# A change to a kernel

A Trainium2 kernel in raw Bass. Each change is traced through the code before it is run; then its result is given, and at the end why.

## The inputs

The reference program's inputs, by name, type and shape:

~~~text
x: float32 [4, 512, 256]
ctx_768: float32 [4, 64, 192]
L0_xattn_Wq: float32 [256, 256]
L0_xattn_bq: float32 [256]
L0_xattn_Wk: float32 [192, 256]
L0_xattn_bk: float32 [256]
L0_xattn_Wv: float32 [192, 256]
L0_xattn_bv: float32 [256]
L0_xattn_Wo: float32 [256, 256]
L0_xattn_bo: float32 [256]
L0_xattn_ln_g: float32 [256]
L0_xattn_ln_b: float32 [256]
L0_xattn_W1: float32 [256, 1024]
L0_xattn_b1: float32 [1024]
L0_xattn_W2: float32 [1024, 256]
L0_xattn_b2: float32 [256]
L1_xattn_Wq1: float32 [256, 1024]
L1_xattn_Wk1: float32 [256, 1024]
L1_xattn_Wv1: float32 [256, 1024]
L1_xattn_Wo1: float32 [1024, 256]
L1_xattn_bo1: float32 [256]
L1_xattn_Wq2: float32 [256, 1024]
L1_xattn_Wk2: float32 [192, 1024]
L1_xattn_Wv2: float32 [192, 1024]
L1_xattn_Wo2: float32 [1024, 256]
L1_xattn_bo2: float32 [256]
L1_xattn_Wp: float32 [256, 2048]
L1_xattn_bp: float32 [2048]
L1_xattn_Wf: float32 [1024, 256]
L1_xattn_bf: float32 [256]
L1_xattn_g1: float32 [256]
L1_xattn_b1: float32 [256]
L1_xattn_g2: float32 [256]
L1_xattn_b2: float32 [256]
L1_xattn_g3: float32 [256]
L1_xattn_b3: float32 [256]
L2_xattn_pre_w1: float32 [192, 256]
L2_xattn_pre_w2: float32 [256, 256]
L2_xattn_norm_w: float32 [4, 256]
L2_xattn_in_proj_w: float32 [4, 1024, 256]
L2_xattn_conv_w: float32 [4, 512, 4]
L2_xattn_conv_b: float32 [4, 512]
L2_xattn_x_proj_w: float32 [4, 48, 512]
L2_xattn_dt_proj_w: float32 [4, 512, 16]
L2_xattn_dt_proj_b: float32 [4, 512]
L2_xattn_A_log: float32 [4, 512, 16]
L2_xattn_D_param: float32 [4, 512]
L2_xattn_out_proj_w: float32 [4, 256, 512]
L2_xattn_final_norm_w: float32 [256]
L3_xattn_ln1_g: float32 [256]
L3_xattn_ln1_b: float32 [256]
L3_xattn_ln2_g: float32 [256]
L3_xattn_ln2_b: float32 [256]
L3_xattn_ln3_g: float32 [256]
L3_xattn_ln3_b: float32 [256]
L3_xattn_sa_wq: float32 [256, 256]
L3_xattn_sa_bq: float32 [256]
L3_xattn_sa_wk: float32 [256, 256]
L3_xattn_sa_bk: float32 [256]
L3_xattn_sa_wv: float32 [256, 256]
L3_xattn_sa_bv: float32 [256]
L3_xattn_sa_wo: float32 [256, 256]
L3_xattn_sa_bo: float32 [256]
L3_xattn_ca_wq: float32 [256, 256]
L3_xattn_ca_bq: float32 [256]
L3_xattn_ca_wk: float32 [256, 192]
L3_xattn_ca_bk: float32 [256]
L3_xattn_ca_wv: float32 [256, 192]
L3_xattn_ca_bv: float32 [256]
L3_xattn_ca_wo: float32 [256, 256]
L3_xattn_ca_bo: float32 [256]
L3_xattn_mlp_w1: float32 [1024, 256]
L3_xattn_mlp_b1: float32 [1024]
L3_xattn_mlp_w2: float32 [256, 1024]
L3_xattn_mlp_b2: float32 [256]
~~~

## The kernel

This version passes the check below. Parts that the changes do not touch are left out, as marked.

~~~python
import numpy as np
from contextlib import ExitStack
import concourse.bass as bass
from concourse import mybir
F32 = mybir.dt.float32
ALU = mybir.AluOpType
ACT = mybir.ActivationFunctionType
AX = mybir.AxisListType
P = 128
B = 4
T = 512
D = 256
H = 16
KEYS = 64
# ... lines 15 to 18 left out
ND = D // P
EPS = 1e-5
L = 4
DI = 512
NE = DI // P
DS = 16
DR = 16
S2 = KEYS + T
NX = DR + 2 * DS
BANK = 512
CHUNKS = [(0, 256), (256, 512), (768, 512), (1280, 512), (1792, 512)]
NI = len(CHUNKS)
ITEMS = L * NI
# ... lines 32 to 37 stand in the diff
C_M64 = C_MV + 32
C_PAR = C_M64 + 2
C_END = C_PAR + 2
def columns(*parts):
    at, out = 0, {}
# ... lines 43 to 59 left out
V2, V2N = columns(("norm", 2), ("cw", NE * 4), ("cb", NE), ("dtb", NE), ("D", NE), ("A", NE * DS))
# ... lines 61 to 66 left out
def width(g):
    return CHUNKS[g % NI][1]
def layer_of(g):
    return g // NI
def last_of(g):
    return g % NI == NI - 1
# ... lines 73 to 78 stand in the diff
    return list(range(width(g) // P // 2, width(g) // P))
class Steps:
    def __init__(self, sem, known):
        self.sem, self.known, self.n, self.names = sem, known, 0, {}
    def step(self, name=None):
        self.n += 1
        if name is not None:
            assert name not in self.names, name
            self.names[name] = self.n
        return 1
    def at(self, name):
        return self.known.get(name, 1)
class Program:
    def __init__(self, sems, known):
        self.pe, self.act, self.dve, self.pool = (
            Steps(s, known.get(n, {})) for s, n in zip(sems, ("pe", "act", "dve", "pool")))
        self.where = {}
        self.known_where = known.get("where", {})
    def bank_of(self, job):
        return self.known_where.get(job, 0)
    def result(self):
        return {"pe": self.pe.names, "act": self.act.names, "dve": self.dve.names,
                "pool": self.pool.names, "where": self.where}
class Ring:
    def __init__(self, prog, view, slots):
        self.prog, self.view, self.slots, self.i, self.last = prog, view, slots, 0, [None] * len(slots)
    def take(self, job, steps, emptied):
        k = self.i % len(self.slots)
        self.i += 1
        freed, self.last[k] = self.last[k], (steps.sem, steps.at(emptied))
        self.prog.where[job] = self.slots[k]
        return self.view(self.slots[k]), freed
# ... lines 111 to 114 left out
        for k, (heads, half, g, _) in enumerate(blocks):
# ... lines 116 to 133 left out
def build(nc, known, x_in, ctx_in, cst_in, w0_in, w1a_in, w1b_in, v0_in, w2_in, v2_in, w3_in, v3_in, out):
    found = {}
    stack = ExitStack()
    with stack:
        sem = lambda name: stack.enter_context(nc.semaphore(name))
        pe_done, act_done, dve_done, pool_done = (sem(n) for n in ("pe_done", "act_done", "dve_done", "pool_done"))
        engine_sems = (pe_done, act_done, dve_done, pool_done)
        const_loaded, w0_loaded, w1a_loaded, w1b_loaded, w3_loaded = (
            sem(n) for n in ("const_loaded", "w0_loaded", "w1a_loaded", "w1b_loaded", "w3_loaded"))
        x_loaded, x_stored, layer_loaded = sem("x_loaded"), sem("x_stored"), sem("layer_loaded")
# ... lines 144 to 146 left out
        cst = stack.enter_context(nc.sbuf_tensor("cst", [P, C_END], F32))
        ident = cst[:, C_IDENT:C_IDENT + P]
        mean_w = cst[:, C_MEAN:C_MEAN + P]
        def bank(i):
            return psum[:, i * BANK:(i + 1) * BANK]
        def wide(i):
            return psum[:, i * BANK:i * BANK + S2]
        def end_of_block():
            for s in per_block:
                nc.sync.sem_clear(s)
# ... lines 157 to 166 stand in the diff
                self.rs = sb("rs", [P, T])
                self.eps = sb("eps", [P, 1])
                self.ln = sb("ln", [P, ND, T])
                self.pr = sb("pr", [P, 6, T])
# ... lines 171 to 174 left out
                self.mx = sb("mx", [P, 4, H // 2])
# ... lines 176 to 181 stand in the diff
                    b, emptied = self.lin.take(f"{name} {j}", of, f"{name} {j} out")
# ... lines 183 to 188 left out
            def full(self, job):
                return bank(self.prog.bank_of(job))
# ... lines 191 to 446 left out
            def act_self(self, act, name, plan):
                p = self.prog
                for i in range(plan.n + 2):
                    if i < plan.n:
                        for u in (2 * i, 2 * i + 1):
# ... lines 452 to 456 left out
                            nc.scalar.activation(self.pr[:, u % 6, :], self.full(f"{name} s {u}"), ACT.Exp,
                                                 bias=self.nm[:, u % 8:u % 8 + 1],
# ... lines 459 to 476 left out
        with ExitStack() as mem:
            def sb(name, shape):
                return mem.enter_context(nc.sbuf_tensor(f"a_{name}", shape, F32))
# ... lines 480 to 485 left out
            p2 = sb("p2", [P, 2, KEYS])
# ... lines 487 to 493 stand in the diff
                return v0[:, V0[name]:V0[name] + n]
# ... lines 495 to 505 left out
            with nc.Block() as block:
                @block.sync
                def _(sp):
                    sp.dma_start(cst[:, :], cst_in).then_inc(const_loaded, 16)
                    sp.dma_start(v0[:, :], v0_in).then_inc(const_loaded, 16)
                    sp.dma_start(w0[:, :], w0_in).then_inc(w0_loaded, 16)
                @block.gpsimd
                def _(pool):
                    nc.gpsimd.memset(st.eps[:, :], EPS).then_inc(pool_done, 1)
                    pool.wait_ge(pool_done, 1)
            end_of_block()
# ... lines 517 to 523 stand in the diff
                        sp.dma_start(x[:, :, :], x_in[b].rearrange("p (k t) -> p k t", k=ND)).then_inc(x_loaded, 16)
                        sp.dma_start(cx[:, :, :], ctx_in[b].rearrange("p (k t) -> p k t", k=2)).then_inc(x_loaded, 16)
                        h_out = hs[b].rearrange("p (k t) -> p k t", k=ND)
                        sp.wait_ge(act_done, pr.act.at("pre2 out"))
                        sp.dma_start(h_out[:, :, 0:KEYS], p2[:, :, :]).then_inc(x_stored, 16)
                        sp.wait_ge(dve_done, pr.dve.at("l1 down 1 out"))
                        sp.dma_start(h_out[:, :, KEYS:S2], x[:, :, :]).then_inc(x_stored, 16)
                        sp.wait_ge(x_stored, 32)
                    @block.tensor
                    def _(pe):
# ... lines 534 to 759 left out
                    def _(pool):
                        st.pool_cross(pool, "x0")
                        st.pool_self(pool, "s1", plan1)
                        st.pool_cross(pool, "x2")
                found["a"] = pr.result()
                end_of_block()
        with ExitStack() as mem:
            def sb(name, shape):
                return mem.enter_context(nc.sbuf_tensor(f"m_{name}", shape, F32))
            b_written, b_loaded_0, b_loaded_1, wb_loaded = (
                sem(n) for n in ("b_written", "b_loaded_0", "b_loaded_1", "wb_loaded"))
            b_loaded = (b_loaded_0, b_loaded_1)
# ... lines 772 to 788 stand in the diff
            db = sb("db", [P, 4, BANK])
            hh = sb("hh", [P, 2, NE, BANK])
            kept = sb("kept", [P, DS, NE])
            yt, yp = sb("yt", [P, 2, 2, DI]), sb("yp", [P, 2, DI])
            ys = sb("ys", [P, 2, DI])
            yg = sb("yg", [P, NE, BANK])
# ... lines 795 to 801 stand in the diff
            def vec2(g, name, i):
                return va[:, layer_of(g) % 2, V2[name] + i:V2[name] + i + 1]
            pr = Program(engine_sems, known.get("m", {}))
            sides = Ring(pr, bank, list(SIDES))
            turn_d, turn_p = Ring(pr, bank, [TURN_D]), Ring(pr, bank, [TURN_P])
            units = [(g, n, e) for g in range(ITEMS) for n in range(DS) for e in range(NE)]
# ... lines 808 to 817 stand in the diff
                return next((i for i in range(g - 1, -1, -1) if k < len(tiles_p(i))), None)
            def neighbours(g):
                return (g - 1 if g else None), (g + 1 if g + 1 < ITEMS else None)
            with nc.Block() as block:
# ... lines 822 to 829 stand in the diff
                def _(sp):
# ... lines 831 to 836 stand in the diff
                            i, j = divmod(at - 2, 4)
                            sp.wait_ge(pool_done, pr.pool.at(f"{i} db {4 * j + 3} {NE - 1}"))
                        w = width(g)
                        sp.dma_start(bb[:, at % 2, :, 0:w],
                                     rows[g % 2][4 * c:4 * c + 4, 0:w].unsqueeze(0).to_broadcast([P, 4, w]))\
                            .then_inc(b_loaded[at % 2], 16)
                    for i in range(B):
                        sp.dma_start(h[:, :, i * S2:(i + 1) * S2], hs[i].rearrange("p (k t) -> p k t", k=ND))\
                            .then_inc(x_loaded, 16)
# ... lines 846 to 867 stand in the diff
                            .then_inc(x_stored, 16)
# ... lines 869 to 874 stand in the diff
                def _(pe):
                    def product(job, of, emptied, pairs, first, end, w, m=P):
                        if first == 0:
                            _, freed = sides.take(job, of, emptied)
                            if freed:
                                pe.wait_ge(*freed)
# ... lines 881 to 886 left out
                    def in_proj(g, j):
                        w = width(g)
                        if j == 0:
                            pe.wait_ge(dve_done, pr.dve.at(f"{g} xn"))
                            pe.wait_ge(layer_loaded, 32 * (layer_of(g) + 1))
# ... lines 892 to 915 stand in the diff
                            pe.wait_ge(act_done, pr.act.at(f"{g} xi"))
# ... lines 917 to 925 left out
                    def turn_rows(g):
                        s, freed = sides.take(f"{g} bc", pr.dve, f"{g} bc out")
# ... lines 928 to 933 left out
                    def y_back(g, e):
                        s, freed = sides.take(f"{g} yf {e}", pr.dve, f"{g} yd {e}")
# ... lines 936 to 953 left out
                    def side(q, post, pre):
                        if pre is not None:
                            if q == VAR:
                                pe.wait_ge(act_done, pr.act.at(f"{pre} squares"))
                                product(f"{pre} var", pr.dve, f"{pre} xn",
                                        [(mean_w, sq[:, j, 0:width(pre)]) for j in range(ND)], 0, ND, width(pre))
                            for j in range(NE):
                                if q == IN[j]:
# ... lines 962 to 971 stand in the diff
                                x_proj(pre, 2 * (q - XD))
                            if q == BCT:
# ... lines 974 to 984 stand in the diff
                            s, freed = turn_d.take(f"{g} ht {n} {t}", pr.dve, f"{g} y {n} {t}")
                        else:
                            s, freed = turn_p.take(f"{g} ht {n} {t}", pr.act, f"{g} ys {n} {t}")
                        if t == 0:
                            pe.wait_ge(dve_done, pr.dve.at(f"{g} scan {n} {NE - 1}"))
                        if freed:
                            pe.wait_ge(*freed)
# ... lines 992 to 994 left out
                    def add(g, n, k):
# ... lines 996 to 1027 left out
                    for q in range(NE * DS):
                        side(q, ITEMS - 1, None)
                @block.scalar
                def _(act):
                    def decay(u):
# ... lines 1033 to 1039 stand in the diff
                                act.wait_ge(pool_done, pr.pool.at(f"rates {layer_of(g)}"))
                        if u >= len(DECAY):
                            i, m, f = units[u - len(DECAY)]
                            act.wait_ge(dve_done, pr.dve.at(f"{i} scan {m} {f}"))
                        nc.scalar.activation(bank(DECAY[u % len(DECAY)])[:, 0:w], dt[:, g % 2, e, 0:w], ACT.Exp,
                                             scale=am[:, layer_of(g) % 2, e * DS + n:e * DS + n + 1])\
                            .then_inc(act_done, pr.act.step(f"{g} da {n} {e}"))
                    def scaled(g, n, k):
# ... lines 1048 to 1053 left out
                        nc.scalar.activation(ys[:, k, :], bank(TURN_P), ACT.Identity,
                                             scale=bc[:, g % 2, t, DR + DS + n:DR + DS + n + 1], bias=0.0)\
# ... lines 1056 to 1062 left out
                    def side(q, post, pre):
                        if post is not None:
                            for k in range(len(tiles_p(post))):
                                if q == 4 + 2 * k:
                                    act.wait_ge(pe_done, pr.pe.at(f"{post} sum {LAST} {k}"))
                                    if post:
                                        act.wait_ge(pe_done, pr.pe.at(f"{post - 1} yf {NE - 1}"))
                                    nc.scalar.activation(yp[:, k, :], bank(SUMS[k]), ACT.Copy)\
                                        .then_inc(act_done, pr.act.step(f"{post} sum {k} out"))
                        if pre is not None:
                            prepare(q, pre, width(pre))
                    def prepare(q, g, w):
# ... lines 1075 to 1081 stand in the diff
                                nc.scalar.activation(sq[:, j, 0:w], h[:, j, at:at + w], ACT.Square)\
                                    .then_inc(act_done, pr.act.step(f"{g} squares" if j else None))
                        if q == VAR + 1:
                            act.wait_ge(pe_done, pr.pe.at(f"{g} var"))
# ... lines 1086 to 1089 left out
                            nc.scalar.activation(s, s, ACT.Exp, scale=-0.5)\
                                .then_inc(act_done, pr.act.step(f"{g} rstd"))
# ... lines 1092 to 1100 stand in the diff
                                nc.scalar.activation(xi[:, g % 2, j, 0:w], full(f"{g} conv {j}")[:, 0:w], ACT.Identity,
                                                     bias=vec2(g, "cb", j))\
# ... lines 1103 to 1136 stand in the diff
                                .then_inc(act_done, pr.act.step(f"{g} xi"))
                        if q == XD + 2:
# ... lines 1139 to 1176 left out
                @block.vector
                def _(dve):
                    def side(q, post, pre):
# ... lines 1180 to 1186 stand in the diff
                                    dve.wait_ge(pe_done, pr.pe.at(f"{post} yf {e}"))
                                    nc.vector.scalar_tensor_tensor(yg[:, e, 0:w], xi[:, post % 2, e, 0:w],
# ... lines 1189 to 1195 stand in the diff
                        if pre is not None:
                            prepare(q, pre, width(pre))
                    def prepare(q, g, w):
                        at = start_of(g)
                        for k in range(ND):
                            if q == VAR + 2 + k:
                                dve.wait_ge(act_done, pr.act.at(f"{g} rstd"))
                                if k == 0:
                                    dve.wait_ge(layer_loaded, 32 * (layer_of(g) + 1))
                                    if g:
                                        dve.wait_ge(pe_done, pr.pe.at(f"{g - 1} in {2 * NE - 1}"))
                                nc.vector.scalar_tensor_tensor(xn[:, k, 0:w], h[:, k, at:at + w], vec2(g, "norm", k),
                                                               full(f"{g} var")[:, 0:w], ALU.mult, ALU.mult)\
                                    .then_inc(dve_done, pr.dve.step(f"{g} xn" if k else None))
                        if q == BCT + 1:
                            n = w // P
                            dve.wait_ge(pe_done, pr.pe.at(f"{g} bc"))
# ... lines 1213 to 1236 stand in the diff
                        dve.wait_ge(pool_done, pr.pool.at(f"{g} db {n} {e}"))
# ... lines 1238 to 1249 left out
                    def add(g, n, t):
# ... lines 1251 to 1277 left out
                def _(pool):
                    def state_input(u):
# ... lines 1280 to 1283 left out
                        if n == 0:
                            pool.wait_ge(pool_done, pr.pool.at(f"{g} u {e}"))
# ... lines 1286 to 1288 left out
                        nc.gpsimd.tensor_tensor(db[:, u % 4, 0:w], us[:, g % 2, e, 0:w], bb[:, at % 2, n % 4, 0:w],
                                                ALU.mult).then_inc(pool_done, pr.pool.step(f"{g} db {n} {e}"))
                    def rates(layer):
# ... lines 1292 to 1319 stand in the diff
                        if pre is not None:
# ... lines 1321 to 1346 stand in the diff
                                .then_inc(pool_done, pr.pool.step(f"{g} cut"))
# ... lines 1348 to 1361 left out
        with ExitStack() as mem:
            def sb(name, shape):
                return mem.enter_context(nc.sbuf_tensor(f"c_{name}", shape, F32))
# ... lines 1365 to 1375 left out
            st = Dense("c", sb, 4)
# ... lines 1377 to 1383 stand in the diff
                return v3[:, V3[name]:V3[name] + n]
            with nc.Block() as block:
                @block.sync
                def _(sp):
                    sp.dma_start(v3[:, :], v3_in).then_inc(w3_loaded, 16)
                    sp.dma_start(w3[:, :], w3_in).then_inc(w3_loaded, 16)
                @block.gpsimd
                def _(pool):
                    nc.gpsimd.memset(st.eps[:, :], EPS).then_inc(pool_done, 1)
# ... lines 1393 to 1399 stand in the diff
                        sp.dma_start(x[:, :, :], hs[b].rearrange("p (k t) -> p k t", k=ND)[:, :, KEYS:S2])\
                            .then_inc(x_loaded, 16)
                        sp.dma_start(cx[:, :, :], ctx_in[b].rearrange("p (k t) -> p k t", k=2)).then_inc(x_loaded, 16)
                        sp.wait_ge(dve_done, pr.dve.at("l3 down 1 out"))
                        sp.dma_start(out[b].rearrange("p (k t) -> p k t", k=ND), x[:, :, :]).then_inc(x_stored, 16)
                        sp.wait_ge(x_stored, 16)
                    @block.tensor
                    def _(pe):
# ... lines 1408 to 1461 left out
                    def _(act):
                        act.wait_ge(w3_loaded, 32)
                        act.wait_ge(x_loaded, 32)
                        st.act_norm(act, "nf", x)
                        act.wait_ge(pe_done, pr.pe.at("k4"))
                        for j in range(2):
                            nc.scalar.activation(ksb[:, j, :], st.full("k4")[:, j * KEYS:(j + 1) * KEYS], ACT.Identity,
                                                 bias=vec3("ck")[:, j:j + 1])\
                                .then_inc(act_done, pr.act.step("k4 out" if j else None))
                        st.act_norm(act, "n4")
                        for t in range(NT):
                            act.wait_ge(pe_done, pr.pe.at(f"v3 {t}"))
                            for g in range(2):
                                nc.scalar.activation(
                                    v3s[:, t, g, :].rearrange("p (j c) -> p j c", c=144)[:, :, 0:16],
                                    st.full(f"v3 {t}")[:, g * P:(g + 1) * P].rearrange("p (j d) -> p j d", d=16),
                                    ACT.Copy).then_inc(act_done, pr.act.step(f"v3 {t} out" if g else None))
                        st.act_self(act, "s3", plan3)
                        st.act_norm(act, "n5")
                        st.act_cross(act, "x3")
                        st.act_norm(act, "n6")
                        st.act_mlp(act, "l3", vec3("b1", 8), hid)
# ... lines 1484 to 1501 left out
                            nc.vector.tensor_scalar(q3[:, j, :], st.full(f"q3 {j}"), vec3("sq")[:, j:j + 1], 0.25,
                                                    ALU.add, ALU.mult).then_inc(dve_done, pr.dve.step(f"q3 {j} out"))
# ... lines 1504 to 1532 left out
                    def _(pool):
                        st.pool_self(pool, "s3", plan3)
                        st.pool_cross(pool, "x3")
# ... lines 1536 to 1583 left out
def kernel(**inputs):
# ... lines 1585 to 1587 left out
    known = {}
    for _ in range(2):
        nc = _bacc.Bacc("TRN2", target_bir_lowering=False, num_devices=1)
        args = {n: nc.dram_tensor(n, a.shape, F32, kind="ExternalInput").ap() for n, a in arrays.items()}
        out = nc.dram_tensor("y_out", (B, P, ND * T), F32, kind="ExternalOutput").ap()
        known = build(nc, known, out=out, **args)
# ... lines 1594 to 1596 left out
~~~

## The check

Each version is built for the chip and then run in the instruction-level simulator with its race detector on. The run must end, and the outputs must be finite and agree with the reference within bounds. A version can fail by a data race, a semaphore race, a deadlock, NaN or inf, wrong values, a read of memory that it has not written, or a refusal by the build. The simulator fills memory that was never written with NaN and refuses most reads of bytes that still belong to an earlier tile. The race detector takes semaphore waits and drains, with what follows from them, as order. Queue order serves between TensorE's matmuls and transposes, except in the row-tile case below; on another engine it does not order a compute instruction's write after an earlier compute instruction's read, whatever the distance. It also counts as data races, when nothing orders them, two engines on one PSUM bank and 32-partition quadrant, reads included; two matmuls from different row tiles of one tiling mode into one bank and quadrant; and two Pool instructions in which different Q7 cores both read or both write the same 16 partitions, the cores being counted from each operand's start partition. A wait on an engine's compute instruction covers its earlier compute instructions. Most reads of SBUF or PSUM bytes last written under another tensor's name are refused, padding included.

## Change 1, to the kernel above

~~~diff
--- before.py
+++ after.py
@@ -32,6 +32,7 @@
 EXP_AND_LN = "natural_log_exp_and_others"
 FORGET = 1.0e23
 SLOWEST = 1.0e-20
+CTX3 = 3
 C_IDENT, C_MEAN = 0, P
 C_MK = 2 * P
 C_MV = C_MK + 8
@@ -73,6 +74,16 @@
 def border(g):
     s, w = CHUNKS[g % NI]
     return next((b * S2 - s for b in range(1, B) if s < b * S2 < s + w), None)
+def pieces(g):
+    s, w = CHUNKS[g % NI]
+    b = border(g)
+    cuts = [(0, w)] if b is None else [(0, b), (b, w)]
+    return [(lo, hi, s + lo + CTX3 * ((s + lo) // S2 + 1)) for lo, hi in cuts]
+def written(g, e):
+    return 16 * sum(len(pieces(i)) * (NE if i < g else e + 1) for i in range(g + 1))
+def gathered(g, e):
+    return 16 * sum(4 * len(pieces(i)) * sum(1 for f in range(NE) if f % 2 == e % 2 and (i < g or f <= e))
+                    for i in range(g + 1))
 def tiles_d(g):
     return list(range(width(g) // P // 2))
 def tiles_p(g):
@@ -157,10 +168,8 @@
             nc.all_engine_barrier()
         class Dense:
             def __init__(self, name, sb, heads):
-                self.prog = prog = Program(engine_sems, known.get(name, {}))
-                self.lin = Ring(prog, bank, [0, 1])
-                self.scr = Ring(prog, bank, [2, 3, 4, 5])
-                self.trn = Ring(prog, bank, [6, 7])
+                self.name = name
+                self.count_anew()
                 norm = sb("norm", [P, 2 * ND, T])
                 self.dx = norm[:, 0:ND, :]
                 self.sq = norm[:, ND:2 * ND, :]
@@ -176,6 +185,12 @@
                 self.sm = sb("sm", [P, 4, H // 2])
                 self.ri = sb("ri", [P, 4, H // 2])
                 self.nm, self.smh, self.rih = self.mx[:, 0, :], self.sm[:, 0, :], self.ri[:, 0, :]
+            def count_anew(self):
+                self.prog = prog = Program(engine_sems, known.get(self.name, {}))
+                self.lin = Ring(prog, bank, [0, 1])
+                self.scr = Ring(prog, bank, [2, 3, 4, 5])
+                self.trn = Ring(prog, bank, [6, 7])
+                return prog
             def pe_linear(self, pe, name, w, x, nk, tiles, of, width=T):
                 p = self.prog
                 for j in tiles:
@@ -487,7 +502,6 @@
             st = Dense("a", sb, 2)
             plan1 = SelfPlan([((2 * j, 2 * j + 1), half, j, half == 0) for j in range(8) for half in range(2)])
             st.pt = big[:, 1, :, :].rearrange("p (g h) t -> p g h t", g=2)
-            pr = st.prog
             def mat(t, cols, name, k, n):
                 return t[:, cols[name]:cols[name] + k * n].rearrange("p (k n) -> p k n", k=k)
             def vec(name, n=2):
@@ -517,7 +531,8 @@
             nc.gpsimd.wait_ge(w0_loaded, 16)
             nc.gpsimd.dma_start(w1a[:, :], w1a_in).then_inc(w1a_loaded, 16)
             nc.gpsimd.dma_start(w1b[:, :], w1b_in).then_inc(w1b_loaded, 16)
-            with nc.Fori(0, B) as b:
+            for b in range(B):
+                pr = st.count_anew()
                 with nc.Block() as block:
                     @block.sync
                     def _(sp):
@@ -772,17 +787,23 @@
             rows = nc.dram_tensor("b_rows", (2, DS, BANK), F32, kind="Internal").ap()
             wa, wb = sb("wa", [P, W2A]), sb("wb", [P, W2N - W2A])
             va, am = sb("va", [P, 2, V2N]), sb("am", [P, 2, NE * DS])
-            dcw = sb("dcw", [P, NE, 4, P])
+            line = nc.dram_tensor("x_line", (NE, P, B * (CTX3 + S2)), F32, kind="Internal").ap()
+            x_written, x_gathered_0, x_gathered_1, taps_loaded = (
+                sem(n) for n in ("x_written", "x_gathered_0", "x_gathered_1", "taps_loaded"))
+            x_gathered = (x_gathered_0, x_gathered_1)
+            dcw = sb("dcw", [P, NE, 4, 32])
+            cwt, cwr = sb("cwt", [P, 4, 4 * NE]), sb("cwr", [P, NE, 4])
+            stack4 = sb("stack4", [P, 32])
+            none = sb("none", [P, NE * B * CTX3])
             h = sb("h", [P, ND, B * S2])
-            xc = sb("xc", [P, NE, 3 + BANK])
+            xc = sb("xc", [P, NE, BANK])
+            xr = sb("xr", [P, 2, 4, BANK])
             xi = sb("xi", [P, 2, NE, BANK])
             zs = sb("zs", [P, 2, NE, BANK])
             dt = sb("dt", [P, 2, NE, BANK])
             us = sb("u", [P, 2, NE, BANK])
             bc = sb("bc", [P, 2, NT, NX])
-            spe = sb("spe", [P, NE, BANK])
-            spl, spu = sb("spl", [P, 2, BANK]), sb("spu", [P, 2, BANK])
-            sq = spe[:, 0:ND, :]
+            sq = sb("sq", [P, ND, BANK])
             xd = sb("xd", [NX, BANK])
             xn = sb("xn", [P, ND, BANK])
             bb = sb("bb", [P, 2, 4, BANK])
@@ -795,7 +816,8 @@
             eps2 = sb("eps", [P, 1])
             DECAY, SUMS, TURN_D, TURN_P, SIDES = (0, 1, 2), (3, 4), 5, 6, (7,)
             LAST = DS - 1
-            VAR, YF, IN, CONV, SILU, XD, DTP, BCT, Z, OUT, LOG = 1, 7, (5, 15, 17, 19), 21, 33, 36, 39, 47, 49, 57, 48
+            VAR, IN, YF, CONV, SILU, XD = 1, (6, 8, 10, 12), (14, 16, 22, 28), (18, 20, 24, 26), 28, 31
+            DTP, BCT, SOFT, OUT, Z = 34, 42, 42, (43, 55), 46
             def mat2(name, k, n):
                 t, at = (wa, W2[name]) if W2[name] < W2A else (wb, W2[name] - W2A)
                 return t[:, at:at + k * n].rearrange("p (k n) -> p k n", k=k)
@@ -808,10 +830,6 @@
             steps = [(g, n) for g in range(ITEMS) for n in range(DS)]
             def full(job):
                 return bank(pr.bank_of(job))
-            def low(g, e):
-                return spl[:, e, 0:width(g)] if e < 2 else yp[:, e - 2, 0:width(g)]
-            def up(g, e):
-                return spu[:, e, 0:width(g)] if e < 2 else yt[:, g % 2, e - 2, 0:width(g)]
             def last_turn(g, n):
                 return f"{g} ht {n} {(tiles_d(g) if width(g) > 2 * P else tiles_p(g))[-1]}"
             def before_in_bank(g, k):
@@ -822,8 +840,21 @@
                 @block.gpsimd
                 def _(pool):
                     nc.gpsimd.memset(eps2[:, :], EPS).then_inc(pool_done, 1)
-                    nc.gpsimd.memset(xc[:, :, 0:3], 0.0).then_inc(pool_done, 1)
-                    pool.wait_ge(pool_done, 2)
+                    nc.gpsimd.memset(none[:, :], 0.0).then_inc(pool_done, 1)
+                    nc.gpsimd.tensor_tensor(stack4[:, :], ident[:, 0:32], ident[:, 32:64], ALU.add).then_inc(pool_done, 1)
+                    for k in (2, 3):
+                        pool.wait_ge(pool_done, k + 1)
+                        nc.gpsimd.tensor_tensor(stack4[:, :], stack4[:, :], ident[:, 32 * k:32 * k + 32], ALU.add)\
+                            .then_inc(pool_done, 1)
+                    pool.wait_ge(pool_done, 5)
+                @block.sync
+                def _(sp):
+                    sp.wait_ge(pool_done, 2)
+                    for e in range(NE):
+                        sp.dma_start(line[e].rearrange("p (b s) -> p b s", b=B)[:, :, 0:CTX3],
+                                     none[:, e * B * CTX3:(e + 1) * B * CTX3].rearrange("p (b s) -> p b s", b=B))\
+                            .then_inc(x_stored, 16)
+                    sp.wait_ge(x_stored, 16 * NE)
             end_of_block()
             with nc.Block() as block:
                 @block.sync
@@ -831,6 +862,25 @@
                     def weights(layer):
                         sp.dma_start(wa[:, :], w2_in[layer][:, 0:W2A]).then_inc(layer_loaded, 16)
                         sp.dma_start(va[:, layer % 2, :], v2_in[layer]).then_inc(layer_loaded, 16)
+                        if layer:
+                            sp.wait_ge(pool_done, pr.pool.at(f"taps {layer - 1}"))
+                        for t in range(4):
+                            sp.dma_start(cwt[32 * t:32 * t + 32, :, :],
+                                         v2_in[layer][:, V2["cw"]:V2["cw"] + 4 * NE].rearrange("(j c) x -> c j x", j=4))\
+                                .then_inc(taps_loaded, 16)
+                    def gather(g, e):
+                        sp.wait_ge(act_done, pr.act.at(f"{g} in {e} out"))
+                        for lo, hi, at in pieces(g):
+                            sp.dma_start(line[e][:, at:at + hi - lo], xc[:, e, lo:hi]).then_inc(x_written, 16)
+                        sp.wait_ge(x_written, written(g, e))
+                        if e >= 2 or g:
+                            i, f = (g, e - 2) if e >= 2 else (g - 1, e + 2)
+                            sp.wait_ge(pe_done, pr.pe.at(f"{i} conv {f}"))
+                        for lo, hi, at in pieces(g):
+                            for t in range(4):
+                                sp.dma_start(xr[32 * t:32 * t + 32, e % 2, :, lo:hi],
+                                             line[e][:, at + t - CTX3:at + t - CTX3 + hi - lo]
+                                             .rearrange("(j c) s -> c j s", j=4)).then_inc(x_gathered[e % 2], 16)
                     def chunk(g, c):
                         at = 4 * g + c
                         if at >= 2:
@@ -846,22 +896,35 @@
                     weights(0)
                     sp.dma_start(wb[:, :], w2_in[0][:, W2A:W2N]).then_inc(wb_loaded, 16)
                     sp.wait_ge(x_loaded, 16 * B)
-                    for g in range(ITEMS):
-                        layer = layer_of(g)
+                    def state_rows(g):
                         sp.wait_ge(act_done, pr.act.at(f"{g} xd"))
                         sp.dma_start(rows[g % 2][:, 0:width(g)], xd[DR:DR + DS, 0:width(g)]).then_inc(b_written, 16)
                         sp.wait_ge(b_written, 16 * (g + 1))
-                        chunk(g, 0)
-                        chunk(g, 1)
-                        if last_of(g) and layer + 1 < L:
+                    for e in range(NE):
+                        gather(0, e)
+                    state_rows(0)
+                    chunk(0, 0)
+                    chunk(0, 1)
+                    for g in range(ITEMS):
+                        layer, more = layer_of(g), g + 1 < ITEMS
+                        if last_of(g) and more:
                             sp.wait_ge(pe_done, pr.pe.at(f"{g} in {2 * NE - 1}"))
-                            sp.wait_ge(dve_done, pr.dve.at(f"{g} dt {NE - 1}"))
                             weights(layer + 1)
                         if layer and g % NI == 1:
                             sp.wait_ge(pe_done, pr.pe.at(f"{g - 2} out 1"))
                             sp.dma_start(wb[:, :], w2_in[layer][:, W2A:W2N]).then_inc(wb_loaded, 16)
+                        if more:
+                            gather(g + 1, 0)
+                            gather(g + 1, 1)
                         chunk(g, 2)
+                        if more:
+                            gather(g + 1, 2)
+                            gather(g + 1, 3)
+                            state_rows(g + 1)
                         chunk(g, 3)
+                        if more:
+                            chunk(g + 1, 0)
+                            chunk(g + 1, 1)
                     for i in range(B):
                         sp.wait_ge(dve_done, pr.dve.at(f"{ITEMS - NI + i + 1} h 1"))
                         sp.dma_start(hs[i].rearrange("p (k t) -> p k t", k=ND), h[:, :, i * S2:(i + 1) * S2])\
@@ -869,6 +932,7 @@
                     sp.wait_ge(x_stored, 16 * B)
                     sp.wait_ge(layer_loaded, 32 * L)
                     sp.wait_ge(wb_loaded, 16 * L)
+                    sp.wait_ge(taps_loaded, 16 * 4 * L)
                     for s in b_loaded:
                         sp.wait_ge(s, 16 * 2 * ITEMS)
                 @block.tensor
@@ -892,24 +956,18 @@
                         lhs = mat2("in", ND, 2 * DI)
                         product(f"{g} in {j}", pr.act, f"{g} in {j} out",
                                 [(lhs[:, k, j * P:(j + 1) * P], xn[:, k, 0:w]) for k in range(ND)], 0, ND, w)
-                    def conv(g, e, taps):
-                        w, b = width(g), border(g)
-                        if taps[0] == 3:
-                            _, freed = sides.take(f"{g} conv {e}", pr.act, f"{g} conv {e} out")
-                            if freed:
-                                pe.wait_ge(*freed)
-                            pe.wait_ge(act_done, pr.act.at(f"{g} in {e} out"))
-                        if (e, taps[0]) == (0, 3):
-                            if g:
-                                pe.wait_ge(pool_done, pr.pool.at(f"{g - 1} context"))
+                    def conv(g, e):
+                        w = width(g)
+                        b, freed = sides.take(f"{g} conv {e}", pr.act, f"{g} conv {e} out")
+                        if freed:
+                            pe.wait_ge(*freed)
+                        if e == 0:
                             pe.wait_ge(pool_done, pr.pool.at(f"taps {layer_of(g)}"))
-                        for tap in taps:
-                            back = 3 - tap
-                            for lo, hi in ((0, w),) if back == 0 or b is None else ((0, b), (b + back, w)):
-                                mm = nc.tensor.matmul(full(f"{g} conv {e}")[:, lo:hi], dcw[:, e, tap, :], xc[:, e, lo + tap:hi + tap],
-                                                      start=tap == 3, stop=tap == 0 and hi == w)
-                        if taps[-1] == 0:
-                            mm.then_inc(pe_done, pr.pe.step(f"{g} conv {e}"))
+                        pe.wait_ge(x_gathered[e % 2], gathered(g, e))
+                        for j in range(4):
+                            mm = nc.tensor.matmul(b[32 * j:32 * j + 32, 0:w], dcw[:, e, j, :], xr[:, e % 2, j, 0:w],
+                                                  start=True, stop=True)
+                        mm.then_inc(pe_done, pr.pe.step(f"{g} conv {e}"))
                     def x_proj(g, first):
                         w = width(g)
                         if first == 0:
@@ -962,10 +1020,8 @@
                                     in_proj(pre, j)
                                 if q == Z + 2 * j:
                                     in_proj(pre, NE + j)
-                                if q == CONV + 3 * j:
-                                    conv(pre, j, (3, 2))
-                                if q == CONV + 3 * j + 1:
-                                    conv(pre, j, (1, 0))
+                                if q == CONV[j]:
+                                    conv(pre, j)
                                 if q == DTP + 2 * j:
                                     dt_proj(pre, j)
                             if q in (XD, XD + 1):
@@ -974,11 +1030,11 @@
                                 turn_rows(pre)
                         if post is not None:
                             for e in range(NE):
-                                if q == YF + 2 * e:
+                                if q == YF[e]:
                                     y_back(post, e)
                             for j in range(ND):
                                 for half in range(2):
-                                    if q == OUT + 3 * j + half:
+                                    if q == OUT[j] + half:
                                         out_proj(post, j, 2 * half)
                     def turn(g, n, t):
                         if t in tiles_d(g):
@@ -1033,7 +1089,8 @@
                         g, n, e = units[u]
                         w = width(g)
                         if n == 0:
-                            act.wait_ge(dve_done, pr.dve.at(f"{g} dt {e}"))
+                            if e == 0:
+                                act.wait_ge(act_done, pr.act.at(f"{g} dt"))
                             if border(g) is not None:
                                 act.wait_ge(pool_done, pr.pool.at(f"{g} cut"))
                             if g % NI == 0 and e == 0:
@@ -1075,7 +1132,7 @@
                         at = start_of(g)
                         if q == 0:
                             if g:
-                                act.wait_ge(dve_done, pr.dve.at(f"{g - 1} dt {NE - 1}"))
+                                act.wait_ge(pe_done, pr.pe.at(f"{g - 1} var"))
                             if g >= NI:
                                 act.wait_ge(dve_done, pr.dve.at(f"{g - NI} h 1"))
                             for j in range(ND):
@@ -1092,9 +1149,11 @@
                         for j in range(NE):
                             if q == IN[j] + 1:
                                 act.wait_ge(pe_done, pr.pe.at(f"{g} in {j}"))
-                                nc.scalar.activation(xc[:, j, 3:3 + w], full(f"{g} in {j}")[:, 0:w], ACT.Copy)\
+                                if g:
+                                    act.wait_ge(x_written, written(g - 1, j))
+                                nc.scalar.activation(xc[:, j, 0:w], full(f"{g} in {j}")[:, 0:w], ACT.Copy)\
                                     .then_inc(act_done, pr.act.step(f"{g} in {j} out"))
-                            if q == CONV + 3 * j + 2:
+                            if q == CONV[j] + 1:
                                 if j == 0 and g >= 2:
                                     act.wait_ge(dve_done, pr.dve.at(f"{g - 2} yd {NE - 1}"))
                                 act.wait_ge(pe_done, pr.pe.at(f"{g} conv {j}"))
@@ -1103,34 +1162,21 @@
                                     .then_inc(act_done, pr.act.step(f"{g} conv {j} out"))
                             if q == DTP + 2 * j + 1:
                                 act.wait_ge(pe_done, pr.pe.at(f"{g} dt {j}"))
-                                if j == 0:
-                                    act.wait_ge(pool_done, pr.pool.at(f"{g} context"))
-                                nc.scalar.activation(spe[:, j, 0:w], full(f"{g} dt {j}")[:, 0:w], ACT.Abs,
-                                                     bias=vec2(g, "dtb", j))\
-                                    .then_inc(act_done, pr.act.step(f"{g} abs {j}"))
-                                nc.scalar.activation(xc[:, j, 3:3 + w], full(f"{g} dt {j}")[:, 0:w], ACT.Relu,
+                                if j == 0 and g >= 2:
+                                    act.wait_ge(pool_done, pr.pool.at(f"{g - 2} u {NE - 1}"))
+                                nc.scalar.activation(dt[:, g % 2, j, 0:w], full(f"{g} dt {j}")[:, 0:w], ACT.Identity,
                                                      bias=vec2(g, "dtb", j))\
                                     .then_inc(act_done, pr.act.step(f"{g} dt {j} in"))
-                            if q == DTP + 2 * j + 2:
-                                act.wait_ge(act_done, pr.act.at(f"{g} abs {j}"))
-                                nc.scalar.activation(spe[:, j, 0:w], spe[:, j, 0:w], ACT.Exp, scale=-1.0)\
-                                    .then_inc(act_done, pr.act.step(f"{g} exp {j}"))
-                            if q == DTP + 2 * j + 3:
-                                act.wait_ge(act_done, pr.act.at(f"{g} exp {j}"))
-                                if j == 2 and g >= 2:
-                                    act.wait_ge(pe_done, pr.pe.at(f"{g - 2} yf {NE - 1}"))
-                                nc.scalar.activation(low(g, j), spe[:, j, 0:w], ACT.Square, scale=0.5 ** 0.5)\
-                                    .then_inc(act_done, pr.act.step(f"{g} half {j}"))
                             if q == Z + 2 * j + 1:
                                 if j == 0 and g >= 2:
                                     act.wait_ge(pool_done, pr.pool.at(f"{g - 2} yg {NE - 1}"))
                                 act.wait_ge(pe_done, pr.pe.at(f"{g} in {NE + j}"))
                                 nc.scalar.activation(zs[:, g % 2, j, 0:w], full(f"{g} in {NE + j}")[:, 0:w], ACT.Copy)\
                                     .then_inc(act_done, pr.act.step(f"{g} in {NE + j} out"))
-                        if q == LOG:
-                            for j in range(NE):
-                                nc.scalar.activation(dt[:, g % 2, j, 0:w], spe[:, j, 0:w], ACT.Ln, bias=1.0)\
-                                    .then_inc(act_done, pr.act.step(f"{g} log1p {j}"))
+                        if q == SOFT:
+                            act.wait_ge(act_done, pr.act.at(f"{g} dt {NE - 1} in"))
+                            nc.scalar.activation(dt[:, g % 2, :, 0:w], dt[:, g % 2, :, 0:w], ACT.Softplus)\
+                                .then_inc(act_done, pr.act.step(f"{g} dt"))
                         if q == SILU:
                             act.wait_ge(act_done, pr.act.at(f"{g} conv {NE - 1} out"))
                             nc.scalar.activation(xi[:, g % 2, :, 0:w], xi[:, g % 2, :, 0:w], ACT.Silu)\
@@ -1180,7 +1226,7 @@
                         if post is not None:
                             w, at = width(post), start_of(post)
                             for e in range(NE):
-                                if q == YF + 2 * e + 1:
+                                if q == YF[e] + 1:
                                     s = full(f"{post} yf {e}")[:, 0:w]
                                     if (e, post > 0) == (0, True):
                                         dve.wait_ge(pe_done, pr.pe.at(f"{post - 1} out 1"))
@@ -1189,7 +1235,7 @@
                                                                    vec2(post, "D", e), s, ALU.mult, ALU.add)\
                                         .then_inc(dve_done, pr.dve.step(f"{post} yd {e}"))
                             for j in range(ND):
-                                if q == OUT + 3 * j + 2:
+                                if q == OUT[j] + 2:
                                     dve.wait_ge(pe_done, pr.pe.at(f"{post} out {j}"))
                                     nc.vector.tensor_tensor(h[:, j, at:at + w], h[:, j, at:at + w], full(f"{post} out {j}")[:, 0:w],
                                                             ALU.add).then_inc(dve_done, pr.dve.step(f"{post} h {j}"))
@@ -1213,24 +1259,6 @@
                             nc.vector.tensor_copy(bc[:, g % 2, 0:n, :],
                                                   full(f"{g} bc")[:, 0:n * NX].rearrange("p (i c) -> p i c", i=n))\
                                 .then_inc(dve_done, pr.dve.step(f"{g} bc out"))
-                        for e in range(NE):
-                            d = dt[:, g % 2, e, 0:w]
-                            if q == DTP + 2 * e + 6:
-                                dve.wait_ge(pool_done, pr.pool.at(f"{g} lower {e}"))
-                                nc.vector.scalar_tensor_tensor(up(g, e), up(g, e), 2.0 / 3.0, low(g, e), ALU.mult, ALU.add)\
-                                    .then_inc(dve_done, pr.dve.step(f"{g} upper {e}"))
-                            if q == LOG + 2 + (3 * e) // 2:
-                                dve.wait_ge(act_done, pr.act.at(f"{g} log1p {e}"))
-                                nc.vector.tensor_tensor(d, d, low(g, e), ALU.max)\
-                                    .then_inc(dve_done, pr.dve.step(f"{g} bounded {e}"))
-                            if q == LOG + 2 + (3 * e + 1) // 2:
-                                dve.wait_ge(dve_done, pr.dve.at(f"{g} bounded {e}"))
-                                nc.vector.tensor_tensor(d, d, up(g, e), ALU.min)\
-                                    .then_inc(dve_done, pr.dve.step(f"{g} max {e}"))
-                            if q == LOG + 2 + (3 * e + 2) // 2:
-                                dve.wait_ge(dve_done, pr.dve.at(f"{g} max {e}"))
-                                nc.vector.tensor_tensor(d, d, xc[:, e, 3:3 + w], ALU.add)\
-                                    .then_inc(dve_done, pr.dve.step(f"{g} dt {e}"))
                     def scan(g, n, e):
                         w, u = width(g), NE * (DS * g + n) + e
                         dve.wait_ge(act_done, pr.act.at(f"{g} da {n} {e}"))
@@ -1292,28 +1320,27 @@
                         pool.wait_ge(act_done, pr.act.at(f"rates {layer}"))
                         nc.gpsimd.tensor_scalar(am[:, layer % 2, :], am[:, layer % 2, :], -1.0, -SLOWEST,
                                                 ALU.mult, ALU.min).then_inc(pool_done, pr.pool.step(f"rates {layer}"))
-                    def taps(g, e):
+                    def taps(g):
                         layer = layer_of(g)
-                        if e == 0:
-                            pool.wait_ge(layer_loaded, 32 * (layer + 1))
-                            if g:
-                                pool.wait_ge(pe_done, pr.pe.at(f"{g - 1} conv {NE - 1}"))
-                        for tap in range(4):
-                            nc.gpsimd.tensor_scalar(dcw[:, e, tap, :], ident, vec2(g, "cw", 4 * e + tap), 1.0,
-                                                    ALU.mult, ALU.mult)\
-                                .then_inc(pool_done, pr.pool.step(f"taps {layer}" if (e, tap) == (NE - 1, 3) else None))
-                    def lower(g, e, w):
-                        pool.wait_ge(act_done, pr.act.at(f"{g} half {e}"))
-                        if e == 2 and g >= 2:
-                            pool.wait_ge(pe_done, pr.pe.at(f"{g - 2} yf {NE - 1}"))
-                        nc.gpsimd.tensor_tensor(up(g, e), spe[:, e, 0:w], low(g, e), ALU.mult).then_inc(pool_done, pr.pool.step())
+                        pool.wait_ge(layer_loaded, 32 * (layer + 1))
+                        pool.wait_ge(taps_loaded, 16 * 4 * (layer + 1))
+                        if g:
+                            pool.wait_ge(pe_done, pr.pe.at(f"{g - 1} conv {NE - 1}"))
+                        for t in range(4):
+                            for e in range(NE):
+                                nc.gpsimd.tensor_copy(cwr[32 * t:32 * t + 32, e, :],
+                                                      cwt[32 * t:32 * t + 32, :, 4 * e + t]).then_inc(pool_done, pr.pool.step())
                         pool.wait_ge(pool_done, pr.pool.n)
-                        nc.gpsimd.tensor_tensor(low(g, e), spe[:, e, 0:w], low(g, e), ALU.subtract).then_inc(pool_done, pr.pool.step(f"{g} lower {e}"))
+                        for e in range(NE):
+                            for j in range(4):
+                                nc.gpsimd.tensor_scalar(dcw[:, e, j, :], stack4[:, :], cwr[:, e, j:j + 1], 1.0,
+                                                        ALU.mult, ALU.mult)\
+                                    .then_inc(pool_done, pr.pool.step(f"taps {layer}" if (e, j) == (NE - 1, 3) else None))
                     def side(q, post, pre):
                         if post is not None:
                             w = width(post)
                             for e in range(NE):
-                                if q == YF + 2 * e + 2:
+                                if q == YF[e] + 2:
                                     pool.wait_ge(dve_done, pr.dve.at(f"{post} yd {e}"))
                                     nc.gpsimd.tensor_tensor(yg[:, e, 0:w], yg[:, e, 0:w], zs[:, post % 2, e, 0:w],
                                                             ALU.mult).then_inc(pool_done, pr.pool.step(f"{post} yg {e}"))
@@ -1321,26 +1348,18 @@
                             prepare(q, pre)
                     def prepare(q, g):
                         w = width(g)
+                        if g % NI == 0 and q == 8:
+                            taps(g)
                         for e in range(NE):
-                            if g % NI == 0 and q == 16 + 2 * e:
-                                taps(g, e)
-                            if q == DTP + 2 * e + 4:
-                                lower(g, e, w)
-                            if q == LOG + 3 + (3 * e + 2) // 2:
-                                pool.wait_ge(dve_done, pr.dve.at(f"{g} dt {e}"))
+                            if q == SOFT + 3 + 2 * e:
+                                if e == 0:
+                                    pool.wait_ge(act_done, pr.act.at(f"{g} dt"))
                                 nc.gpsimd.tensor_tensor(us[:, g % 2, e, 0:w], dt[:, g % 2, e, 0:w],
                                                         xi[:, g % 2, e, 0:w], ALU.mult)\
                                     .then_inc(pool_done, pr.pool.step(f"{g} u {e}"))
                         if q == 30 and g % NI == 0:
                             rates(layer_of(g))
-                        if q == SILU:
-                            pool.wait_ge(pe_done, pr.pe.at(f"{g} conv {NE - 1}"))
-                            if last_of(g):
-                                nc.gpsimd.memset(xc[:, :, 0:3], 0.0).then_inc(pool_done, pr.pool.step(f"{g} context"))
-                            else:
-                                nc.gpsimd.tensor_copy(xc[:, :, 0:3], xc[:, :, w:w + 3])\
-                                    .then_inc(pool_done, pr.pool.step(f"{g} context"))
-                        if q == LOG + 10 and border(g) is not None:
+                        if q == SOFT + 10 and border(g) is not None:
                             b = border(g)
                             pool.wait_ge(pool_done, pr.pool.at(f"{g} u {NE - 1}"))
                             nc.gpsimd.memset(dt[:, g % 2, :, b:b + 1], FORGET)\
@@ -1377,7 +1396,6 @@
             plan3 = SelfPlan([(tuple(8 * g + odd + 2 * i for i in range(4)), half, g, (half, odd) == (0, 0))
                               for g in range(2) for half in range(2) for odd in range(2)], 4)
             st.pt = sb("pt", [P, 2, 4, T])
-            pr = st.prog
             def mat3(name, k=2, n=D):
                 return w3[:, W3[name]:W3[name] + k * n].rearrange("p (k n) -> p k n", k=k)
             def vec3(name, n=2):
@@ -1393,7 +1411,8 @@
                     nc.gpsimd.memset(v3s[:, :, :, :], 0.0).then_inc(pool_done, 1)
                     pool.wait_ge(pool_done, 2)
             end_of_block()
-            with nc.Fori(0, B) as b:
+            for b in range(B):
+                pr = st.count_anew()
                 with nc.Block() as block:
                     @block.sync
                     def _(sp):
~~~

### Trace

1. The hunks in order.
   - `CTX3`, `pieces`, `written` and `gathered`: address and count helpers.
   - `Dense.count_anew`: a fresh `Program` and Rings for each batch trip. `Fori` becomes a Python loop in phases a and c.
   - Middle phase, buffers: DRAM `line`, semaphores `x_written`, `x_gathered_0/1` and `taps_loaded`, buffers `cwt`, `cwr`, `stack4`, `none` and `xr`. `dcw` shrinks, `xc` loses its context columns, `spe/spl/spu` go, `sq` stands alone.
   - The `side` times are renumbered. A first block builds `stack4` and zeroes the context of `line`.
   - Sync: `weights` loads `cwt`; `gather` writes `line` and reads four shifted copies into `xr`; the main order changes.
   - PE: the conv is four matmuls into four 32-partition quadrants.
   - ACT: one Softplus replaces Abs/Relu/Exp/Square/Ln. DVE loses the dt chain.
   - Pool: `taps` is rewritten; `lower` and `context` go.

2. Does unrolling upset the counters? Each trip makes a new `Program`, so `assert name not in self.names` meets an empty dictionary, and each trip ends in `end_of_block()`. The Dense methods read `self.prog`, which `count_anew` replaces. `found["a"]` is identical every trip. This closes.

3. First block, Pool counts: eps gives 1, `none` 2, the first sum 3. For k=2 the wait is 3 and the increment makes 4; for k=3 the wait is 4 and then 5; the last wait is 5. The in-place sums are ordered. Each operand starts at partition 0, so core k keeps partitions 16k to 16k+15 throughout. Sync waits for 2 before it reads `none`, then for 64 on `x_stored`. The last block again waits `16 * B` on `x_stored`, a semaphore that phase a reuses with a count from zero each trip, so it is cleared between blocks. Closed.

4. Is the convolution the same sum? `stack4[p,m]` is 1 where p mod 32 = m. `cwr[32t+c,e,j]` takes `cwt[32t+c,j,4e+t]`, which the load `(j c) x -> c j x` makes the weight of channel 32j+c, tap t. `xr[32t+c,j,s]` is `line[32j+c, at+t-3+s]`. Tap 3 is the current column, as in the old `xc[lo+tap]`. The output lands at `b[32j:32j+32]`. The values agree.

5. Addresses of `line`: g=0 has pieces (0,256) at 0+3=3, and t=0 reads column 0, zeroed. g=1 spans 256 to 768 with border 320: (0,320) at 259, and (320,512) at 576+6=582. Batch 1 starts at 579 with three zeros, so t=0 reads 579. Last chunk: s=1792, width 512, border 1728 lies before it, so at=1792+3*4=1804, ending at 2316 = 4*579. In bounds, and previously written columns come from chunks for which sync waited on `x_written`.

6. Four matmuls with `start=True` in one bank: each has all 128 rows and 32 columns, so they share one row tile and differ in quadrant. The Trainium skill's PSUM page says the clearing covers the bank on the quadrants written, so no matmul clears another's bits. No conflict follows.

7. Are the gather counts exact? For g=0, e=0: one piece, four DMAs, 64 on `x_gathered[0]`; `gathered(0,0)` = 16*4*1 = 64. For e=2 it is 128. The increments for e=2 come only after sync waits for `0 conv 0`, and PE waited 64 before that. For g=1, e=0 sync waits for `0 conv 2`. `x_written` is waited to its full count before the next write. The ACT overwrite of `xc` waits `written(g - 1, j)`. These close.

8. Deadlock? During item g sync runs gathers 0 and 1 of g+1 (ACT at q=7, 9), then chunk(g,2), needed at n=8, that is q=32. Gathers 2 and 3 follow at q=11 and 13 with `conv 0`, `conv 1` at q=18, 20. `xd` comes shortly after q=31, and chunk(g,3) is needed about q=48. At g=4, `weights(1)` waits for `4 in 7`, prepared during item 3. No cycle is seen.

9. Softplus: `dt` columns 0:w of all four e are written by Identity with the dtb bias, then ACT waits for `dt 3 in` before the in-place call. Decay waits for `{g} dt`, Pool `u` too, and the cut follows `u`. The reuse of `dt` two items later waits for `u` of g-2; the decays of g-2 are earlier on ACT, and their completion is implied by scans and turns of an item long finished. How the simulator evaluates Softplus is not printed. This stays open but is not a printed fault.

10. Pool `taps`, now: `cwr[32 * t:32 * t + 32, e, :]` from `cwt[32 * t:32 * t + 32, :, 4 * e + t]`. Cores are counted from the operand's start: for t=1 core 0 serves partitions 32 to 47 and core 1 serves 48 to 63. In a start-0 instruction over 128 partitions those belong to cores 2 and 3. For t=3 core 0 serves 96 to 111, elsewhere core 6's.

11. After the copies, `pool.wait_ge(pool_done, pr.pool.n)` orders them before the `tensor_scalar` over all partitions. Among the copies, different t touch different partitions and equal t the same cores. That side closes.

12. Before the copies? For g=0 no printed Pool work precedes them in that block, and the barrier covers earlier ones. For g=5, `taps` runs at q=8 while item 4 is current. Pool has by then issued some `4 db n e`, which read `us` and `bb` and write `db` on all 128 partitions from start 0. The waits in `taps` are:
    - `layer_loaded` 64 and `taps_loaded` 128: sync issued these in its g=4 trip after chunk(4,1), at=17, divmod(15,4) = (3,3), that is `3 db 15 3`. They cover db only through item 3.
    - `pe_done` at `4 conv 3`, issued during item 3's steps.

    None covers item 4's latest db instructions.

13. Could another line order it? The printed db code waits only before a db, not after; the next Pool wait of its own kind is the one after the copies. `yg` begins at q=16, later. The Pool driver loop is left out, but a scan wait there would cover only dbs already consumed. The Trainium skill's GPSIMD page says consecutive Pool instructions are not a barrier between Q7 cores. So core 2 of a db and core 0 of a t=1 copy may both read, and both write, partitions 32 to 47 with nothing between them. The same repeats at g=10 and g=15.

14. Weighing: arithmetic, counts, banks and queue order hold up on the printed lines. Softplus is a lesser doubt. The offset-partition copies following db work with no `pool_done` wait match the check's Pool rule at layer 1, on every run. The forecast is a data race.

Verdict before the run: it fails with a data race (chance of passing: 24 in 100).

### Result

The version deadlocked.

~~~text
DeadlockException: Deadlock detected!
simulate(): machine quiescent with 12 timeline(s) still parked — deadlock:
  Core 0: DVE waits for ACT, ACT waits for DVE.
  Core 0: DVE is stuck at I-27407 (EventSemaphore, just before kernel.py:1274): act_done (Sem101) is 188 and must be >= 190. ACT I-21309 (Activation, kernel.py:1160) would add 1, but comes 1 instruction after I-21308, where ACT is stuck; 2963 more instructions would add to it.
  Core 0: ACT is stuck at I-21308 (EventSemaphore, just before kernel.py:1160): dve_done (Sem102) is 121 and must be >= 135. DVE I-27408 (TensorScalarPtr, kernel.py:1274) would add 1, but comes 1 instruction after I-27407, where DVE is stuck; 2682 more instructions would add to it.
  Core 0: PL is stuck at I-34031 (TensorTensor, kernel.py:1317): dve_done (Sem102) is 121 and must be >= 122. DVE I-27408 (TensorScalarPtr, kernel.p
~~~

## Trying a fix

ACT is parked before line 1160, the `conv {j}` activation into `xi`, on `dve_done` 135 at 121. DVE, parked before line 1274 (likely the scan), needs `act_done` 190 at 188; Pool's 122 is cut. At `q == CONV[0] + 1`, 19, ACT waits for `{g - 2} yd {NE - 1}`. With `pre` likely two past `post`, that is `post`'s `yd 3`, which the new `YF` puts at `YF[3] + 1`, 29, behind scans whose decays ACT has not issued. Formerly these stood at 23 and 14. The renumbering line is at fault. Per-channel waits alone leave `conv 3 out` at 27 before 29, so the times must change: all `yf` before the first `conv`, and `SILU` no earlier than 29. The offset copies of step 13 lack a wait too, so `taps` gets one.

~~~diff
--- before.py
+++ after.py
@@ -817,5 +817,5 @@
             DECAY, SUMS, TURN_D, TURN_P, SIDES = (0, 1, 2), (3, 4), 5, 6, (7,)
             LAST = DS - 1
-            VAR, IN, YF, CONV, SILU, XD = 1, (6, 8, 10, 12), (14, 16, 22, 28), (18, 20, 24, 26), 28, 31
+            VAR, IN, YF, CONV, SILU, XD = 1, (6, 8, 10, 12), (14, 16, 18, 20), (22, 24, 26, 28), 29, 31
             DTP, BCT, SOFT, OUT, Z = 34, 42, 42, (43, 55), 46
             def mat2(name, k, n):
@@ -1327,4 +1327,5 @@
                         if g:
                             pool.wait_ge(pe_done, pr.pe.at(f"{g - 1} conv {NE - 1}"))
+                            pool.wait_ge(pool_done, pr.pool.n)
                         for t in range(4):
                             for e in range(NE):
~~~

`yd 3` now stands at 21 and ACT asks for it at 23. The uses of bank 7 stay two apart, and `xi` is finished at 29, before `XD` at 31. Sync's last gathers wait for `conv 0` and `conv 1` at 22 and 24, still before `conv 2` and `conv 3`. The Pool wait names only increments already issued. Softplus, the left-out loops and faults in later items, which the first run never reached, remain the risk. Chance of passing: 66 in 100.

The patched version passed the check.

The run confirms that the cycle is gone and that no race is left in the check; the patched version was not run on a chip. The reordering cures the deadlock, but gives up the interleaving of `yf` and `conv`. "all `yf` before the first `conv`" is one choice: `yf 3` before `conv 3`, with a wait per channel, is another place to mend. "The uses of bank 7 stay two apart" is false: `BCT` 42, `OUT[0]` 43. The Pool wait was not tested alone.

## Why change 1 failed

The deciding rule comes from the code: a wait must not need later work of its own queue. Before the change, `yd 3` stood nine steps ahead of the activation that waited for it, so the same wait was met. The Trainium skill's PSUM page gives ScalarE and VectorE strict FIFO queues, so a chip would hang too.

The trace in hindsight. Step 8 went wrong. It followed the sync order and the new conv times on PE ("`conv 0`, `conv 1` at q=18, 20") and closed with "No cycle is seen", without testing the ACT side of those times. The unchanged wait for `yd {NE - 1}` is printed as context in the ACT hunk, and `YF`, `CONV` and both `+ 1` tests are printed. With `pre` two past `post`, they show the block at g = 2. The driver loops that set this distance and DVE's line 1274 are left out, but the wait for `{g - 2} yd` and the counts in the message fit it.

Steps 10 to 13 found a separate Pool hazard, first possible at g = 5; the failing run stopped earlier, so it was not reached there. The hazard of two cores on the same 16 partitions is real on trn2. The patched version keeps the offset-partition copies and puts a wait for all earlier counted Pool instructions before them.

Step 14 repeated the error of step 8 when it said that queue order holds up; it assumed the queues got as far as layer 1, and ranked that race above a stop that comes earlier.

To carry over. When a change renumbers the steps of a software pipeline, recompute for every surviving cross-engine wait the step of the waiter and of its producer; a producer at a later step of the same loop deadlocks if its engine needs the waiter's later work.
